# A change to a kernel

A Trainium2 kernel in raw Bass for eight cores. Each change is traced through the code before it is run; then its result is given, and at the end why.

## The inputs

From the reference program:

~~~python
kernel_name = 'mk_seq_postln_d1_jaxref_2048_ff2b0a'
def setup_inputs(seed: int = 0):
    np.random.seed(seed)
    _w = jnp.asarray
    def _L0_attn_setup():
        import jax, jax.numpy as jnp
        import numpy as np
        H = 16
        KVH = 4
        D = 128
        HID = 2048
        EPS = 1e-06
        GROUPS = H // KVH
        def elu_plus_one(x):
            return jax.nn.elu(x) + 1.0
        def _repeat_kv(x, b, s):
            x = x.reshape(b, s, KVH, 1, D)
            x = jnp.broadcast_to(x, (b, s, KVH, GROUPS, D))
            return x.reshape(b, s, H * D)
        def _split_heads(x, b, s, nh):
            return x.reshape(b, s, nh, D).transpose(0, 2, 1, 3)
        key = jax.random.key(seed)
        ks = jax.random.split(key, 8)
        s = 0.02
        return {'hidden_states': jax.random.normal(ks[0], (2, 4096, HID), jnp.float32), 'Wq': jax.random.normal(ks[1], (H * D, HID), jnp.float32) * s, 'bq': jnp.zeros((H * D,), jnp.float32), 'Wk': jax.random.normal(ks[2], (KVH * D, HID), jnp.float32) * s, 'bk': jnp.zeros((KVH * D,), jnp.float32), 'Wv': jax.random.normal(ks[3], (KVH * D, HID), jnp.float32) * s, 'bv': jnp.zeros((KVH * D,), jnp.float32), 'Wo': jax.random.normal(ks[4], (HID, H * D), jnp.float32) * s}
    _L0_attn_in = _L0_attn_setup()
    def _L0_ffn_setup():
        import jax, jax.numpy as jnp
        import numpy as np
        D_MODEL = 2048
        D_FF = 8192
        def absmean_quant(w):
            scale = jnp.mean(jnp.abs(w))
            mask = (jnp.abs(w) >= scale * 0.7).astype(w.dtype)
            return jnp.sign(w) * mask
        key = jax.random.key(seed)
        k_x, k_w1, k_w2 = jax.random.split(key, 3)
        x = jax.random.normal(k_x, (4, 4096, D_MODEL), dtype=jnp.float32)
        w1 = jax.random.normal(k_w1, (D_FF, D_MODEL), dtype=jnp.float32)
        b1 = jnp.zeros((D_FF,), dtype=jnp.float32)
        w2 = jax.random.normal(k_w2, (D_MODEL, D_FF), dtype=jnp.float32)
        b2 = jnp.zeros((D_MODEL,), dtype=jnp.float32)
        return {'x': x, 'w1': w1, 'b1': b1, 'w2': w2, 'b2': b2}
    _L0_ffn_in = _L0_ffn_setup()
    _d = {
        "L0_attn_hidden_states": _L0_attn_in["hidden_states"],
        "L0_attn_Wq": _L0_attn_in["Wq"],
        "L0_attn_bq": _L0_attn_in["bq"],
        "L0_attn_Wk": _L0_attn_in["Wk"],
        "L0_attn_bk": _L0_attn_in["bk"],
        "L0_attn_Wv": _L0_attn_in["Wv"],
        "L0_attn_bv": _L0_attn_in["bv"],
        "L0_attn_Wo": _L0_attn_in["Wo"],
        "L0_ffn_w1": _L0_ffn_in["w1"],
        "L0_ffn_b1": _L0_ffn_in["b1"],
        "L0_ffn_w2": _L0_ffn_in["w2"],
        "L0_ffn_b2": _L0_ffn_in["b2"],
    }
    _x0 = _d["L0_attn_hidden_states"]
    _d["L0_attn_hidden_states"] = jax.random.normal(jax.random.fold_in(jax.random.key(seed), 1), (4, 4096, 2048), dtype=_x0.dtype)
    del _x0
    return _d
~~~

## The kernel

This version passes the check below. Parts that the changes do not touch are left out, as marked.

~~~python
import contextlib
import numpy as np
import concourse.bass as bass
import concourse.mybir as mybir
from concourse.bass_utils import run_bass_kernel_spmd
F32 = mybir.dt.float32
BF16 = mybir.dt.bfloat16
FP8 = mybir.dt.float8e4
AF = mybir.ActivationFunctionType
ALU = mybir.AluOpType
EPS_ATTN = 1e-6
EPS_LN = 1e-5
# ... lines 13 to 16 left out
KB = 1024
# ... lines 18 to 29 left out
NU = 64
# ... lines 31 to 53 left out
WO_BANK = [7, 1, 2, 0]
CL_BANK = [[3, 1, 2, 0], [4, 7, 5, 6], [0, 1, 2, 3], [4, 5, 6, 7]]
F2_BANK = [[4, 5, 6, 7], [0, 1, 2, 3]]
THR1_ITEM = 30
# ... lines 58 to 64 stand in the diff
    es = contextlib.ExitStack()
    def din(name, shape):
        return nc.dram_tensor(name, shape, F32, kind="ExternalInput").ap()
    xb = din("xb", [8, 4, 128, 2048])
    xres = din("xres", [16, 128, 2048])
    wkh = din("wkh", [4, 128, 2048])
# ... lines 71 to 75 left out
    bq = din("bq", [128, 16])
    bk = din("bk", [128, 512])
    bv = din("bv", [128, 512])
    b1 = din("b1", [128, 64])
# ... lines 80 to 86 stand in the diff
    R3 = nc.alloc_sbuf_tensor("R3", [128, 32768], BF16)
    RW = nc.alloc_sbuf_tensor("RW", [128, 16384], BF16)
# ... lines 89 to 95 stand in the diff
    mbf, mbb, mb8 = MB.ap(), MB.bitcast(BF16).ap(), MB.bitcast(FP8).ap()
    mcf, mcb, mc8 = MC.ap(), MC.bitcast(BF16).ap(), MC.bitcast(FP8).ap()
    ident = nc.alloc_sbuf_tensor("ident", [128, 128], BF16).ap()
    kvsb = nc.alloc_sbuf_tensor("kvsb", [128, 512], BF16).ap()
    ksrep = nc.alloc_sbuf_tensor("ksrep", [128, 512], BF16).ap()
    bq_sb = nc.alloc_sbuf_tensor("bq_sb", [128, 16], F32).ap()
    bq1_sb = nc.alloc_sbuf_tensor("bq1_sb", [128, 16], F32).ap()
    b1_sb = nc.alloc_sbuf_tensor("b1_sb", [128, 64], F32).ap()
    stats = nc.alloc_sbuf_tensor("stats", [128, 8 * 24], F32).ap()
# ... lines 105 to 110 stand in the diff
    c_eps_ln = nc.alloc_sbuf_tensor("c_eps_ln", [128, 1], F32).ap()
    PBt = [nc.alloc_psum_tensor(f"PB{i}", [128, 512], F32) for i in range(8)]
    PB = [t.ap() for t in PBt]
# ... lines 114 to 118 left out
    def x_quarter(blk, q):
        base = r3 if blk < 4 else r1
        o = (blk % 4) * 8192 + q * 2048
        return base[:, o:o + 2048]
# ... lines 123 to 126 left out
    def stage(j):
        return maf[:, j * 2048:(j + 1) * 2048] if j < 2 else mbf[:, 0:2048]
# ... lines 129 to 131 left out
    bk1bc, bvbc = mbf[:, 2048:2560], mbf[:, 2560:3072]
# ... lines 133 to 171 left out
        base, o = (rw, 0) if g < 2 else (r1, 0)
# ... lines 173 to 175 left out
        base, o = (rw, 0) if half == 0 else (r1, 0)
# ... lines 177 to 184 left out
    def zt(i):
        return mcf[:, 2048 + (i % 2) * 512: 2048 + (i % 2 + 1) * 512]
    def w2q_sb(s, g, q):
        if s == 0 and g == 0 and q < W2_PRE:
            o = 2 * q * KB if q < 4 else (2 + 2 * q) * KB
            return mb8[:, o:o + 2 * KB]
        return r38[:, q * 2048:(q + 1) * 2048]
    def w_half_block(fc, hf):
        return w1q_sb(fc)[:, hf * 1024:(hf + 1) * 1024]
    def w_sum(j, i):
        o = (j % 2) * 5120 + i * 1024
        return rw8[:, o:o + 1024]
# ... lines 197 to 199 left out
    def xsum(P, i):
        o = (P * 3 + i) * 4096
        return r1[:, o:o + 4096]
    def tq(u, i):
# ... lines 204 to 212 stand in the diff
    def hid(fc, half):
        if half == 0:
            o = (24576 + fc * 512) if fc < 12 else (fc - 12) * 512 if fc < 60 else 30720 + (fc - 60) * 512
            return r1[:, o:o + 512]
        if fc < 32:
            return rw[:, fc * 512:(fc + 1) * 512]
        return r3[:, 16384 + (fc - 32) * 512: 16384 + (fc - 31) * 512]
    def hid_rows(a, b, half):
# ... lines 221 to 229 stand in the diff
        return stats[:, (c % 8) * 24:(c % 8 + 1) * 24]
    def sem(name):
# ... lines 232 to 240 stand in the diff
    d_wq = sems("d_wq", 3)
    d_wo = sems("d_wo", 2)
    d_yi, d_y, d_x1 = sems("d_yi", 3), sems("d_y", 3), sems("d_x1_", 3)
    d_w2s = sems("d_w2s", 2)
# ... lines 245 to 253 stand in the diff
    (v_init, v_kb, v_sk, v_sv, v_kvev, v_m, v_sq, v_at, v_y, v_bn, v_ag, v_x1, v_xb, v_thr,
     v_b, v_w1, v_w2, v_z, v_bz, v_ln, v_lt, v_bs, v_q, v_wk) = [
        sem(n) for n in ("v_init", "v_kb", "v_sk", "v_sv", "v_kvev", "v_m", "v_sq", "v_at", "v_y",
                         "v_bn", "v_ag", "v_x1", "v_xb", "v_thr", "v_b", "v_w1", "v_w2", "v_z",
                         "v_bz", "v_ln", "v_lt", "v_bs", "v_q", "v_wk")]
    a_e, a_abs, a_eq, a_l, a_r, a_x1T, a_ls, a_rs, a_h, a_c, a_ls2, a_rs2 = [
        sem(n) for n in ("a_e", "a_abs", "a_eq", "a_l", "a_r", "a_x1T", "a_ls", "a_rs", "a_h",
                         "a_c", "a_ls2", "a_rs2")]
    p_id, p_b2, p_bs, p_q = [sem(n) for n in ("p_id", "p_b2", "p_bs", "p_q")]
    M1, M4, M5, M6, M7, M2, M3 = range(1, 8)
    def n_m(u, i):
        return 7 * (u - NU_CL) + i
    C1, C4, C5 = 1, 2, 3
    def n_c(u, i):
        return 3 * (u - NU_CL) + i
    VF1, VF2, VH1, VF, VC21, VH2, VC12, VC22 = range(1, 9)
    def n_q(u, i):
        return 8 * (u - NU_CL) + i
# ... lines 272 to 274 left out
    def n_hs(j):
        return 16 * (j + 1)
    Q5, Q1, Q6, Q7, Q2 = range(1, 6)
    def n_qs(j, i):
        return 5 * (j - NU_CL // 2) + i
# ... lines 280 to 299 left out
    def w2_signal(r):
        return d_s7 if r < W2_PRE else (d_st[0], d_st[1], d_mc)[(r - W2_PRE) % 3]
    def w2_load_no(r):
        if r < W2_PRE:
# ... lines 304 to 323 stand in the diff
            e.dma_start(out=stage(w_slot(i)), in_=w_tile(i)).then_inc(d_st[w_slot(i)], 16)
        for i in range(NW_ATT):
            load_w(i)
# ... lines 327 to 373 left out
        load_w1(NFC - 1)
# ... lines 375 to 431 stand in the diff
        e.memset(ident, 1.0).then_inc(p_id)
        e.wait_ge(p_id, 1)
        e.affine_select(ident, ident, pattern=[[-1, 128]], compare_op=ALU.is_equal, fill=0.0,
                        base=0, channel_multiplier=1).then_inc(p_id)
        for blk in range(1, 8):
# ... lines 437 to 470 left out
        def sum_block(j, i):
# ... lines 472 to 478 left out
            else:
# ... lines 480 to 483 left out
                e.tensor_tensor(w_sum(j, k), x, y, op, saturate=False).then_inc(p_q)
        for i in (Q5, Q1, Q6, Q7, Q2):
            sum_block(2, i)
        for u in range(NU_CL, NU):
            j, P = u // 2, u % 2
# ... lines 489 to 543 stand in the diff
            e.wait_ge(v_sv, sc + 1)
            for h in range(4):
                ins = e.matmul(PB[4 + h][:, 0:129], sk_sb(sc)[:, h * 128:(h + 1) * 128],
# ... lines 547 to 549 left out
        def quarter(blk, q, w, done):
            for c in range(4):
                if q == 0 and w is wv_sb:
                    e.wait_ge(v_kb, 4 * blk + c + 1)
                elif q == 0 and blk == 1:
                    e.wait_ge(v_sv, c + 1)
                for dc in range(4 * q, 4 * q + 4):
                    ins = e.matmul(PB[c], x_oth(blk, dc)[:, c * 128:(c + 1) * 128], w(dc),
# ... lines 558 to 571 stand in the diff
            quarter(0, q, wv_sb, t_v)
        for q in range(4):
            e.wait_ge(d_xq[q], 16)
# ... lines 575 to 578 left out
        for sc in range(8, NSC):
            blk, cc = sc // 4, sc % 4
# ... lines 581 to 689 left out
        for u in range(NU_CL, NU):
# ... lines 691 to 730 left out
            if P == 0:
                e.wait_ge(p_q, n_qs(j, Q2))
            if not first:
                e.wait_ge(v_q, n_q(u - 1, VF))
            product(u, M2, w_sum(j, 4), xblk(P, 0, 0))
# ... lines 736 to 787 stand in the diff
        e.memset(c_eps_at, EPS_ATTN).then_inc(v_init)
        e.memset(c_eps_ln, EPS_LN).then_inc(v_init)
# ... lines 790 to 801 stand in the diff
            if 4 <= sc < 8:
                e.wait_ge(v_sk, sc - 3)
            elif sc >= 10:
                e.wait_ge(v_sk, sc - 1)
            e.tensor_tensor(kb1(sc), PB[bank], bk1bc, ALU.add).then_inc(v_kb)
# ... lines 807 to 966 left out
        for P in range(2):
# ... lines 968 to 1004 left out
        def evict_z(s, g, c):
            i = s * 32 + g * 8 + c
            e.wait_ge(t_z, i + 1)
            e.wait_ge(d_zt[i % 2], 16 * (i // 2 + 1))
            e.tensor_tensor(zt(i), PB[F2_BANK[c // 4][c % 4]], zt(i), ALU.add).then_inc(v_z)
            e.wait_ge(v_z, i + 1)
            e.bn_stats(st(c, g), zt(i)).then_inc(v_bz)
        def aggregate(s):
            e.wait_ge(v_bz, 32 * (s + 1))
            e.wait_ge(a_rs, NCH)
            for c in range(8):
                e.bn_aggr(mv[:, 2 * c:2 * c + 2], st_all(c)).then_inc(v_lt)
        for q in range(W2_PRE, 16):
# ... lines 1018 to 1027 stand in the diff
                for q in range(12, 16):
                    tern_w2(g + 1, q)
                for c in range(4):
# ... lines 1031 to 1065 stand in the diff
            e.wait_ge(d_st[j], N_W[i])
            e.activation(stage(j), stage(j), AF.Abs, accum_out=wsum[:, i:i + 1]).then_inc(a_abs)
# ... lines 1068 to 1079 left out
        def inverse(m):
# ... lines 1081 to 1084 left out
                e.wait_ge(v_sk, NSC)
# ... lines 1086 to 1092 stand in the diff
            if n >= 2:
                e.wait_ge(v_sq, n - 1)
            e.activation(eq(n), PB[n % 3], AF.Exp, bias=bq_sb[:, ic:ic + 1]).then_inc(a_eq)
# ... lines 1096 to 1134 left out
        def load_x1r(s, g, c):
            i = s * 32 + g * 8 + c
            if i == 0:
                for j in range(3):
                    e.wait_ge(d_x1[j], 16 * (6 if j == 0 else 5))
                e.wait_ge(v_thr, N_THR[2])
            if i >= 2:
                e.wait_ge(d_zs[i % 2], n_zst(i - 2))
                e.wait_ge(v_bz, i - 1)
            e.dma_start(out=zt(i), in_=x1s[s * 8 + c, :, g * 512:(g + 1) * 512]).then_inc(d_zt[i % 2], 16)
# ... lines 1145 to 1161 stand in the diff
                gelu(u, th, par, PB[CL_BANK[u][o]])
# ... lines 1163 to 1173 left out
        for u in range(NU_CL, NU):
# ... lines 1175 to 1194 left out
            e.wait_ge(v_q, n_q(u, VC21))
            gelu(u, 0, 1, tq(u, 1))
        store_hid(NU - 1, 0)
        e.wait_ge(v_q, n_q(NU - 1, VC12))
        gelu(NU - 1, 1, 0, tq(NU - 1, 2))
# ... lines 1200 to 1236 stand in the diff
        block.vector(vector_program)
# ... lines 1238 to 1265 left out
        b, half = c // 2, c % 2
# ... lines 1267 to 1280 left out
        b, half = c // 2, c % 2
        outp[b, half * 2048:(half + 1) * 2048, :] = res.results[c]["out"]
    return outp
~~~

## The check

Each version is built for the chip and then run in the instruction-level simulator with its race detector on. The run must end, and the outputs must be finite and agree with the reference within bounds. A version can fail by a data race, a semaphore race, a deadlock, NaN or inf, wrong values, a read of memory that it has not written, or a refusal by the build. The simulator fills memory that was never written with NaN and refuses most reads of bytes that still belong to an earlier tile.

## Change 1, to the kernel above

~~~diff
--- before.py
+++ after.py
@@ -58,7 +58,9 @@
 W1_PRE = 4
 PRE_ITEM = [48, 52, 56, 60]
 PRE2_QUAD = [40, 43, 46, 49, 52, 55, 58]
-LN_FIRST = 4
+NV = 8
+NSUM = 16
+SUM_MC = 20
 W2_PRE = 7
 def build_nc():
     nc = bass.Bass("TRN2", target_bir_lowering=False)
@@ -80,7 +82,9 @@
     b2 = din("b2", [128, 2048])
     out = nc.dram_tensor("out", [2048, 2048], F32, kind="ExternalOutput").ap()
     x1s = nc.dram_tensor("x1s", [16, 128, 2048], F32, kind="Internal").ap()
-    hd = nc.dram_tensor("hd", [2, 2, 128, 64 * 512], BF16, kind="Internal").ap()
+    hd = nc.dram_tensor("hd", [2, 128, 64 * 512], BF16, kind="Internal").ap()
+    hdc = nc.dram_tensor("hdc", [2, 4, 128, 64 * 128], BF16, kind="Internal").ap()
+    w2s = nc.dram_tensor("w2s", [2, 5, 128, 32 * 512], FP8, kind="Internal").ap()
     zs = nc.dram_tensor("zs", [16, 128, 2048], F32, kind="Internal").ap()
     w2qd = nc.dram_tensor("w2qd", [4, 128, 64 * 512], FP8, kind="Internal").ap()
     R1 = nc.alloc_sbuf_tensor("R1", [128, 32768], BF16)
@@ -89,7 +93,7 @@
     MA = nc.alloc_sbuf_tensor("MA", [128, 4096], F32)
     MB = nc.alloc_sbuf_tensor("MB", [128, 4096], F32)
     MC = nc.alloc_sbuf_tensor("MC", [128, 3072], F32)
-    r1, r1f = R1.ap(), R1.bitcast(F32).ap()
+    r1, r1f, r18 = R1.ap(), R1.bitcast(F32).ap(), R1.bitcast(FP8).ap()
     r3, r3f, r38 = R3.ap(), R3.bitcast(F32).ap(), R3.bitcast(FP8).ap()
     rw, rwf, rw8 = RW.ap(), RW.bitcast(F32).ap(), RW.bitcast(FP8).ap()
     maf, mab = MA.ap(), MA.bitcast(BF16).ap()
@@ -105,6 +109,9 @@
     mv = nc.alloc_sbuf_tensor("mv", [128, 16], F32).ap()
     lnv = nc.alloc_sbuf_tensor("lnv", [128, 8], F32).ap()
     rstd = nc.alloc_sbuf_tensor("rstd", [128, 8], F32).ap()
+    mv2 = nc.alloc_sbuf_tensor("mv2", [128, 16], F32).ap()
+    lnv2 = nc.alloc_sbuf_tensor("lnv2", [128, 8], F32).ap()
+    rstd2 = nc.alloc_sbuf_tensor("rstd2", [128, 8], F32).ap()
     thr = nc.alloc_sbuf_tensor("thr", [128, 8], F32).ap()
     c_none = nc.alloc_sbuf_tensor("c_none", [128, 1], F32).ap()
     c_eps_at = nc.alloc_sbuf_tensor("c_eps_at", [128, 1], F32).ap()
@@ -204,9 +211,11 @@
         o = 2560 + ((u % 2) * 4 + i) * 512
         return rwf[:, o:o + 512]
     def hb(P, half, par):
-        base, o = (rw, 13312) if P == 0 else (r1, 30720)
-        o += half * 1024 + par * 512
-        return base[:, o:o + 512]
+        if P == 1:
+            v = hb_half(1, half).rearrange("p (c two s) -> p c two s", c=4, two=2)
+            return v[:, :, par, :]
+        o = 13312 + half * 1024 + par * 512
+        return rw[:, o:o + 512]
     def hb_half(P, half):
         base, o = (rw, 13312) if P == 0 else (r1, 30720)
         return base[:, o + half * 1024: o + (half + 1) * 1024]
@@ -221,9 +230,36 @@
         base, o = (r1, (24576 + a * 512) if a < 12 else (a - 12) * 512 if a < 60 else 30720) if half == 0 else (
             (rw, a * 512) if a < 32 else (r3, 16384 + (a - 32) * 512))
         return base[:, o:o + (b - a) * 512]
-    def zre(c):
-        return stage(c % 3)
-    zbuf = stage
+    zre = mbf[:, 0:2048]
+    def w_blk(i):
+        if i == 1:
+            return r18[:, 0:16 * KB]
+        base, o = {2: (rw8, 0), 3: (r38, 0), 4: (rw8, 16), 5: (r38, 32), 6: (r38, 16), 7: (r38, 48)}[i]
+        return base[:, o * KB:(o + 16) * KB]
+    def h_slot(k):
+        if k < 6:
+            return r1[:, 8192 + k * 4096: 8192 + (k + 1) * 4096]
+        return mbb[:, 4096:8192] if k == 6 else mcb[:, 0:4096]
+    H_SLOT = [(2, 5, 6, 3, 0, 1, 4, 7)]
+    for v in range(1, NV):
+        p = H_SLOT[-1]
+        H_SLOT.append((p[1], p[4], p[5], p[2], p[7], p[0], p[3], p[6]))
+    def h_op(v, i):
+        return h_slot(H_SLOT[v][i - 1])
+    def z_sum(v, half, j):
+        o = half * 2048 + (v % 2 if v < 4 else 1) * 1024 + j * 512
+        return maf[:, o:o + 512]
+    def z_pair(v, half):
+        o = half * 2048 + (v % 2 if v < 4 else 1) * 1024
+        return maf[:, o:o + 1024]
+    def z_row(half):
+        return maf[:, half * 2048:(half + 1) * 2048]
+    def sum_in(n, l, k):
+        o = (n % 2) * 4 * KB + (2 * l + k) * KB
+        return mb8[:, o:o + KB]
+    def sum_out(n, k):
+        o = ((5 * n + k) % 4) * KB
+        return mb8[:, 10 * KB + o: 11 * KB + o] if n < SUM_MC else mc8[:, 8 * KB + o: 9 * KB + o]
     def st(c, g):
         return stats[:, (c % 8) * 24 + g * 6:(c % 8) * 24 + (g + 1) * 6]
     def st_all(c):
@@ -232,9 +268,9 @@
         return es.enter_context(nc.semaphore(name))
     def sems(name, n):
         return [sem(f"{name}{i}") for i in range(n)]
-    d_bq, d_b1, d_bk, d_bv, d_b2 = [sem(n) for n in ("d_bq", "d_b1", "d_bk", "d_bv", "d_b2")]
-    d_wk, d_wv, d_x0, d_xq = sems("d_wk", 4), sems("d_wv", 4), sems("d_x0_", 4), sems("d_xq", 4)
-    d_x = sems("d_x", 8)
+    d_con, d_b2 = sem("d_con"), sem("d_b2")
+    d_wk0, d_kx, d_wv, d_xq = sem("d_wk0"), sems("d_kx", 4), sems("d_wv", 4), sems("d_xq", 4)
+    d_x = {blk: sem(f"d_x{blk}") for blk in range(2, 8)}
     d_st = sems("d_st", 3)
     d_h = sems("d_h", 3)
     d_s7, d_mc = sem("d_s7"), sem("d_mc")
@@ -245,9 +281,10 @@
     d_hs = sems("d_hs", 4)
     d_ha, d_hb = sems("d_ha", 4), sems("d_hb", 4)
     d_zt, d_zs = sems("d_zt", 2), sems("d_zs", 2)
-    d_zl, d_o1, d_zb, d_o2 = sems("d_zl", 3), sems("d_o1_", 3), sems("d_zb", 3), sems("d_o2_", 3)
-    d_w2l = sems("d_w2l", 4)
-    d_o3 = sem("d_o3")
+    d_zl, d_o1, d_o2 = sem("d_zl"), sem("d_o1"), sems("d_o2_", 2)
+    d_sr, d_sw = sems("d_sr", 2), sems("d_sw", 4)
+    d_wl, d_xr, d_zo = sems("d_wl", 7), sems("d_xr", 4), sems("d_zo", 2)
+    v_ln2 = sem("v_ln2")
     t_k, t_v, t_kv, t_q, t_n, t_qk, t_wo, t_tr, t_thr, t_cl, t_m, t_w2, t_z = [
         sem(n) for n in ("t_k", "t_v", "t_kv", "t_q", "t_n", "t_qk", "t_wo", "t_tr", "t_thr",
                          "t_cl", "t_m", "t_w2", "t_z")]
@@ -304,20 +341,34 @@
             return 16 * (r + 1)
         j = (r - W2_PRE) % 3
         return 16 * ((N_ST[j] + 32 if j < 2 else 0) + (r - W2_PRE) // 3 + 1)
+    G5, G2, G1, G4, G3, G7, G6 = range(1, 8)
+    A11, A12, A22, A21 = range(4)
+    F_LAST = {G5: 2, G2: 4, G1: 6, G4: 8, G3: 10, G7: 11, G6: 12}
+    def n_f(v, i):
+        return n_m(NU - 1, M3) + 7 * v + i
+    def n_v(v, k):
+        return n_q(NU - 1, VC22) + 12 * v + k
+    S5, D12, S2, S1, D21 = range(1, 6)
+    def n_s(v, k):
+        return 8 + 5 * v + k
+    def n_sw(n, r):
+        return 16 * len(range(r, 5 * n, 4))
+    def f_bank(v, i):
+        return (7 * v + i + 3) % 8
     def n_zst(i):
         return 16 * (i // 2 + 1)
     def sync_program(e):
-        e.dma_start(out=stage(0), in_=wkh[0]).then_inc(d_wk[0], 16)
-        e.dma_start(out=bk1bc, in_=bk).then_inc(d_bk, 16)
-        e.dma_start(out=bvbc, in_=bv).then_inc(d_bv, 16)
-        e.dma_start(out=bq_sb, in_=bq).then_inc(d_bq, 16)
-        e.dma_start(out=b1_sb, in_=b1).then_inc(d_b1, 16)
+        e.dma_start(out=stage(0), in_=wkh[0]).then_inc(d_wk0, 16)
+        e.dma_start(out=bk1bc, in_=bk).then_inc(d_con, 16)
+        e.dma_start(out=bvbc, in_=bv).then_inc(d_con, 16)
+        e.dma_start(out=bq_sb, in_=bq).then_inc(d_con, 16)
+        e.dma_start(out=b1_sb, in_=b1).then_inc(d_con, 16)
         e.wait_ge(v_sk, 8)
         e.wait_ge(t_kv, 8)
-        def load_hid(P, half, a, b, signal):
-            e.wait_ge(d_hs[2 * P + half], n_hs((b - 1) // 2))
+        def load_hid(half, a, b, signal):
+            e.wait_ge(d_hs[half], n_hs((b - 1) // 2))
             e.dma_start(out=hid_rows(a, b, half),
-                        in_=hd[P, half, :, a * 512:b * 512]).then_inc(signal, 16)
+                        in_=hd[half, :, a * 512:b * 512]).then_inc(signal, 16)
         def load_w(i):
             if W_PREV[i] >= 0:
                 e.wait_ge(a_abs, W_PREV[i] + 1)
@@ -375,57 +426,93 @@
         load_w2(W2_PRE)
         load_w2(W2_PRE + 1)
         e.wait_ge(v_w2, W2_PRE)
-        load_hid(0, 0, 0, 12, d_ha[0])
+        load_hid(0, 0, 12, d_ha[0])
         e.wait_ge(t_m, n_m(62, M3))
-        load_hid(0, 0, 12, 36, d_ha[1])
+        load_hid(0, 12, 36, d_ha[1])
         e.wait_ge(t_m, n_m(63, M3))
         for r in range(W2_PRE + 2, W2_PRE + 5):
             load_w2(r)
-        load_hid(0, 0, 36, 60, d_ha[2])
+        load_hid(0, 36, 60, d_ha[2])
         for r in range(W2_PRE + 5, 15):
             load_w2(r)
         e.wait_ge(d_hs[2], n_hs(31))
         e.wait_ge(d_hs[3], n_hs(31))
-        load_hid(0, 0, 60, 64, d_ha[3])
+        load_hid(0, 60, 64, d_ha[3])
         e.wait_ge(v_q, n_q(63, VC22))
         e.wait_ge(a_h, n_h(63, H22))
         e.wait_ge(d_hs[1], n_hs(31))
-        load_hid(0, 1, 0, 16, d_hb[0])
+        load_hid(1, 0, 16, d_hb[0])
         load_w2(15)
         for i in range(1, 4):
             load_w2(15 + i)
-            load_hid(0, 1, 16 * i, 16 * i + 16, d_hb[i])
+            load_hid(1, 16 * i, 16 * i + 16, d_hb[i])
         for r in range(19, 64):
             load_w2(r)
+        def load_h(v, k):
+            half, kk = (0, 0, 1, 1)[k], (0, 1, 1, 0)[k]
+            dst = h_op(v, {A11: G3, A12: G7, A22: G4, A21: G6}[k])
+            e.dma_start(out=dst, in_=hdc[half, v % 4, :, kk * 4096:(kk + 1) * 4096]).then_inc(d_ha[k], 16)
+        def load_w(gp, i):
+            if i == G5:
+                src = w2qd[2 * gp + 1, :, 16384:32768]
+            elif i == G2:
+                src = w2qd[2 * gp, :, 0:16384]
+            else:
+                src = w2s[gp, {G1: 0, G4: 1, G3: 2, G6: 3, G7: 4}[i]]
+            e.dma_start(out=w_blk(i), in_=src).then_inc(d_wl[i - 1], 16)
         e.wait_ge(t_z, 28)
-        load_hid(1, 0, 0, 12, d_ha[0])
-        load_hid(1, 0, 12, 36, d_ha[1])
-        load_hid(1, 0, 36, 60, d_ha[2])
-        load_hid(1, 0, 60, 64, d_ha[3])
-        def reload_w2(g, qt):
-            if qt < 3:
-                e.wait_ge(t_w2, 15 * (3 + g) + 4 * (qt + 1))
-            else:
-                e.wait_ge(t_z, 8 * (4 + g))
-            e.dma_start(out=r38[:, qt * 8192:(qt + 1) * 8192],
-                        in_=w2qd[g, :, qt * 8192:(qt + 1) * 8192]).then_inc(d_w2l[qt], 16)
+        for k in (A11, A12, A22, A21):
+            load_h(0, k)
         e.wait_ge(d_w2s[0], 16 * 32)
         e.wait_ge(d_w2s[1], 16 * 32)
-        for qt in range(4):
-            reload_w2(0, qt)
-        for i in range(4):
-            load_hid(1, 1, 16 * i, 16 * i + 16, d_hb[i])
-        for g in range(1, 4):
-            for qt in range(4):
-                reload_w2(g, qt)
-        for j in range(3):
-            e.wait_ge(d_o2[j], 16 * (3 if j < 2 else 2))
-        e.wait_ge(d_o3, 16)
+        load_w(0, G5)
+        e.wait_ge(t_w2, 45 + 4)
+        load_w(0, G2)
+        for r in range(4):
+            e.wait_ge(d_sw[r], n_sw(NSUM, r))
+        e.wait_ge(t_w2, 45 + 8)
+        load_w(0, G1)
+        load_w(0, G4)
+        e.wait_ge(t_w2, 45 + 12)
+        load_w(0, G3)
+        e.wait_ge(t_z, 32)
+        load_w(0, G7)
+        load_w(0, G6)
+        for v in range(1, NV):
+            if v == 1:
+                e.wait_ge(v_w2, 64)
+            else:
+                e.wait_ge(t_m, n_f(v - 2, G6))
+            load_h(v, A11)
+            e.wait_ge(t_m, n_f(v - 1, G5))
+            load_h(v, A12)
+            if v == 4:
+                load_w(1, G5)
+                e.wait_ge(t_m, n_f(3, G2))
+                load_w(1, G2)
+            e.wait_ge(t_m, n_f(v - 1, G1))
+            load_h(v, A22)
+            e.wait_ge(t_m, n_f(v - 1, G4))
+            e.wait_ge(v_bs, n_s(v - 1, D21))
+            load_h(v, A21)
+            if v == 4:
+                for r in range(4):
+                    e.wait_ge(d_sw[r], n_sw(2 * NSUM, r))
+                load_w(1, G1)
+                load_w(1, G4)
+                for i in (G3, G7, G6):
+                    e.wait_ge(t_m, n_f(3, i))
+                    load_w(1, i)
+        e.wait_ge(v_ln2, 9)
+        e.dma_start(out=out[1920:2048, 1024:2048], in_=z_row(1)[:, 1024:2048]).then_inc(d_o2[1], 16)
+        e.wait_ge(d_o2[0], 16 * 4)
+        e.wait_ge(d_o2[1], 16 * 5)
+        e.wait_ge(d_o1, 16 * 8)
     def gpsimd_program(e):
         for q in range(4):
             if q >= 1:
-                e.dma_start(out=rw[:, q * 2048:(q + 1) * 2048], in_=wkh[q]).then_inc(d_wk[q], 16)
-            e.dma_start(out=x_quarter(0, q), in_=xb[0, q]).then_inc(d_x0[q], 16)
+                e.dma_start(out=rw[:, q * 2048:(q + 1) * 2048], in_=wkh[q]).then_inc(d_kx[q], 16)
+            e.dma_start(out=x_quarter(0, q), in_=xb[0, q]).then_inc(d_kx[q], 16)
         for q in range(4):
             e.dma_start(out=rw[:, 8192 + q * 2048: 8192 + (q + 1) * 2048],
                         in_=wvh[q]).then_inc(d_wv[q], 16)
@@ -489,55 +576,47 @@
             if j + 1 < 32:
                 for i in (Q5,) if P == 0 else (Q1, Q6, Q7, Q2):
                     sum_block(j + 1, i)
-        def store_w2(g, q):
-            e.wait_ge(v_w2, g * 16 + q + 1)
-            e.dma_start(out=w2qd[g, :, q * 2048:(q + 1) * 2048],
-                        in_=w2q_sb(0, g, q)).then_inc(d_w2s[g % 2], 16)
-        def store_z(s, g, c):
-            i = s * 32 + g * 8 + c
-            e.wait_ge(v_z, i + 1)
-            e.dma_start(out=zs[s * 8 + c, :, g * 512:(g + 1) * 512], in_=zt(i)).then_inc(d_zs[i % 2], 16)
-        for q in range(16):
-            store_w2(0, q)
-        for c in range(4):
-            store_z(0, 0, c)
-        for g in range(4):
-            if g < 3:
-                for q in range(12):
-                    store_w2(g + 1, q)
-            for c in range(4, 8):
-                store_z(0, g, c)
-            if g < 3:
-                for q in range(12, 16):
-                    store_w2(g + 1, q)
-                for c in range(4):
-                    store_z(0, g + 1, c)
-        e.wait_ge(d_zs[0], 16 * 16)
-        e.wait_ge(d_zs[1], 16 * 16)
-        e.wait_ge(d_w2s[0], 16 * 32)
-        e.wait_ge(d_w2s[1], 16 * 32)
-        e.wait_ge(t_z, 32)
-        for c in range(3):
-            e.dma_start(out=zre(c), in_=zs[c]).then_inc(d_zl[c], 16)
+        def load_piece(n):
+            gp, p = n // NSUM, n % NSUM
+            if p == 0:
+                for r in range(2):
+                    e.wait_ge(d_w2s[r], 256 * (gp + 1))
+            for l in range(2):
+                src = w2qd[2 * gp + l].rearrange("p (k c) -> p k c", k=2)[:, :, p * 1024:(p + 1) * 1024]
+                o = (n % 2) * 4 * KB + l * 2 * KB
+                e.dma_start(out=mb8[:, o:o + 2 * KB].rearrange("p (k c) -> p k c", k=2),
+                            in_=src).then_inc(d_sr[n % 2], 16)
+        e.wait_ge(t_z, 8)
+        load_piece(0)
+        load_piece(1)
+        for n in range(2 * NSUM):
+            gp, p = n // NSUM, n % NSUM
+            b11, b12, b21, b22 = sum_in(n, 0, 0), sum_in(n, 1, 0), sum_in(n, 0, 1), sum_in(n, 1, 1)
+            e.wait_ge(d_sr[n % 2], 32 * (n // 2 + 1))
+            if n == SUM_MC:
+                e.wait_ge(d_zs[0], 16 * 16)
+                e.wait_ge(d_zs[1], 16 * 16)
+            for k, (x, y, op) in enumerate(((b11, b22, ALU.add), (b21, b11, ALU.subtract),
+                                            (b12, b22, ALU.subtract), (b11, b12, ALU.add),
+                                            (b21, b22, ALU.add))):
+                m = 5 * n + k
+                if m >= 4:
+                    e.wait_ge(d_sw[m % 4], 16 * (m // 4))
+                e.tensor_tensor(sum_out(n, k), x, y, op, saturate=False).then_inc(p_q)
+                e.wait_ge(p_q, n_qs(31, Q2) + m + 1)
+                e.dma_start(out=w2s[gp, k, :, p * 1024:(p + 1) * 1024],
+                            in_=sum_out(n, k)).then_inc(d_sw[m % 4], 16)
+            if n + 2 < 2 * NSUM:
+                load_piece(n + 2)
         for c in range(8):
+            if c >= 1:
+                e.wait_ge(d_o1, 16 * c)
+            else:
+                for r in range(2):
+                    e.wait_ge(d_zs[r], 16 * 16)
+            e.dma_start(out=zre, in_=zs[c]).then_inc(d_zl, 16)
             e.wait_ge(v_ln, c + 1)
-            e.dma_start(out=out[c * 128:(c + 1) * 128, :], in_=zre(c)).then_inc(d_o1[c % 3], 16)
-            if c + 3 < 8:
-                e.wait_ge(d_o1[c % 3], 16 * (c // 3 + 1))
-                e.dma_start(out=zre(c + 3), in_=zs[c + 3]).then_inc(d_zl[c % 3], 16)
-            if c == LN_FIRST - 1:
-                for k in range(4):
-                    store_z(1, 0, k)
-        for k in range(4, 8):
-            store_z(1, 0, k)
-        for g in range(1, 3):
-            for c in range(8):
-                store_z(1, g, c)
-        for c in range(8):
-            e.wait_ge(v_ln, 8 + c + 1)
-            n = 2048 if c < 7 else 1024
-            e.dma_start(out=out[1024 + c * 128: 1024 + (c + 1) * 128, 0:n],
-                        in_=zbuf(c % 3)[:, 0:n]).then_inc(d_o2[c % 3], 16)
+            e.dma_start(out=out[c * 128:(c + 1) * 128, :], in_=zre).then_inc(d_o1, 16)
     def tensor_program(e):
         def kv_products(sc):
             e.wait_ge(v_sk, sc + 1)
@@ -558,14 +637,11 @@
                                    start=(dc == 0), stop=(dc == 15))
                 if q == 3:
                     ins.then_inc(done)
-        e.wait_ge(d_wk[1], 16)
-        e.wait_ge(d_x0[1], 16)
+        e.wait_ge(d_kx[1], 32)
         for q in range(4):
             if q == 0:
                 e.wait_ge(v_wk, 1)
-            else:
-                e.wait_ge(d_wk[q], 16)
-            e.wait_ge(d_x0[q], 16)
+            e.wait_ge(d_kx[q], 32 if q else 16)
             quarter(0, q, wk_sb, t_k)
         for q in range(4):
             e.wait_ge(d_wv[q], 16)
@@ -736,52 +812,53 @@
             if not first:
                 e.wait_ge(v_q, n_q(u - 1, VH2))
             product(u, M3, w_half_block(2 * j, 0), xblk(P, 0, 1))
-        for s in range(2):
-            for g in range(4 if s == 0 else 3):
-                for P in range(2):
-                    p = s * 8 + 2 * g + P
-                    for q in range(16):
-                        if P == 0:
-                            if s == 0:
-                                e.wait_ge(v_w2, g * 16 + q + 1)
-                            elif q % 4 == 0:
-                                e.wait_ge(d_w2l[q // 4], 16 * (g + 1))
-                        if g == 0 and P == 0 and q in (0, 3, 9, 15):
-                            e.wait_ge(d_ha[(0, 3, 9, 15).index(q)], 16 * (s + 1))
-                        if g == 0 and P == 1 and q % 4 == 0:
-                            e.wait_ge(d_hb[q // 4], 16 * (s + 1))
-                        for j in range(4):
-                            fc = 4 * q + j
-                            for cc in range(4):
-                                if fc == 0:
-                                    if p >= 2:
-                                        e.wait_ge(v_z, 4 * (p - 2) + cc + 1)
-                                    elif p == 0:
-                                        e.wait_ge(a_c, n_c(63, C5))
-                                        e.wait_ge(v_q, n_q(63, VF2) if cc else n_q(62, VC22))
-                                    elif cc == 0:
-                                        e.wait_ge(v_q, n_q(63, VC22))
-                                ins = e.matmul(PB[F2_BANK[P][cc]], hid(fc, P)[:, cc * 128:(cc + 1) * 128],
-                                               w2q_sb(s, g, q)[:, j * 512:(j + 1) * 512],
-                                               start=(fc == 0), stop=(fc == 63))
-                                if fc == 63:
-                                    ins.then_inc(t_z)
-                        if P == 1 and q < 15:
-                            ins.then_inc(t_w2)
-        for c in range(8):
-            e.wait_ge(v_z, 48 + c + 1)
-            for q in range(16):
-                if c == 0 and q % 4 == 0:
-                    e.wait_ge(d_w2l[q // 4], 16 * 4)
-                for j in range(4):
-                    fc = 4 * q + j
-                    ins = e.matmul(PB[F2_BANK[c // 4][c % 4]],
-                                   hid(fc, c // 4)[:, (c % 4) * 128:(c % 4 + 1) * 128],
-                                   w2q_sb(1, 3, q)[:, j * 512:(j + 1) * 512],
-                                   start=(fc == 0), stop=(fc == 63))
-            ins.then_inc(t_z)
+        for g in range(4):
+            for P in range(2):
+                p = 2 * g + P
+                for q in range(16):
+                    if P == 0:
+                        e.wait_ge(v_w2, g * 16 + q + 1)
+                    if g == 0 and P == 0 and q in (0, 3, 9, 15):
+                        e.wait_ge(d_ha[(0, 3, 9, 15).index(q)], 16)
+                    if g == 0 and P == 1 and q % 4 == 0:
+                        e.wait_ge(d_hb[q // 4], 16)
+                    for j in range(4):
+                        fc = 4 * q + j
+                        for cc in range(4):
+                            if fc == 0:
+                                if p >= 2:
+                                    e.wait_ge(v_z, 4 * (p - 2) + cc + 1)
+                                elif p == 0:
+                                    e.wait_ge(a_c, n_c(63, C5))
+                                    e.wait_ge(v_q, n_q(63, VF2) if cc else n_q(62, VC22))
+                                elif cc == 0:
+                                    e.wait_ge(v_q, n_q(63, VC22))
+                            ins = e.matmul(PB[F2_BANK[P][cc]], hid(fc, P)[:, cc * 128:(cc + 1) * 128],
+                                           w2q_sb(0, g, q)[:, j * 512:(j + 1) * 512],
+                                           start=(fc == 0), stop=(fc == 63))
+                            if fc == 63:
+                                ins.then_inc(t_z)
+                    if P == 1 and q < 15:
+                        ins.then_inc(t_w2)
+        for v in range(NV):
+            for i in range(1, 8):
+                m = 7 * v + i - 1
+                if m < 8:
+                    e.wait_ge(v_z, 25 + m)
+                else:
+                    e.wait_ge(v_q, n_v((m - 8) // 7, F_LAST[(m - 8) % 7 + 1]))
+                if v % 4 == 0:
+                    e.wait_ge(d_wl[i - 1], 16 * (v // 4 + 1))
+                if i in (G4, G3):
+                    e.wait_ge(d_ha[A22 if i == G4 else A11], 16 * (v + 2))
+                else:
+                    e.wait_ge(v_bs, n_s(v, {G5: S5, G2: S2, G1: S1, G7: D12, G6: D21}[i]))
+                for f in range(32):
+                    ins = e.matmul(PB[f_bank(v, i)], h_op(v, i)[:, f * 128:(f + 1) * 128],
+                                   w_blk(i)[:, f * 512:(f + 1) * 512], start=(f == 0), stop=(f == 31))
+                ins.then_inc(t_m)
     def vector_program(e):
-        e.wait_ge(d_wk[0], 16)
+        e.wait_ge(d_wk0, 16)
         e.tensor_copy(rw[:, 0:2048], stage(0)).then_inc(v_wk)
         e.wait_ge(v_wk, 1)
         e.memset(c_none, -1.0).then_inc(v_init)
@@ -790,12 +867,12 @@
         e.memset(ones, 1.0).then_inc(v_init)
         for sc in (0, 1, 2, 3, 8, 9):
             e.memset(sv_sb(sc), 1.0).then_inc(v_init)
-        e.wait_ge(d_bk, 16)
+        e.wait_ge(d_con, 64)
         e.tensor_scalar(bk1bc, bk1bc, 1.0, None, ALU.add).then_inc(v_init)
-        e.wait_ge(d_bq, 16)
+        e.wait_ge(d_con, 64)
         e.tensor_scalar(bq1_sb, bq_sb, 1.0, None, ALU.add).then_inc(v_init)
         e.wait_ge(v_init, 12)
-        e.wait_ge(d_bv, 16)
+        e.wait_ge(d_con, 64)
         bv3 = bvbc.rearrange("p (h e) -> p h e", h=4)
         def add_bk(sc, bank):
             e.wait_ge(t_k, sc + 1)
@@ -1018,10 +1095,39 @@
             tern_w2(0, q)
         for c in range(4):
             evict_z(0, 0, c)
+        def h_sums(v, which):
+            a11, a12, a22, a21 = [h_op(v, i) for i in (G3, G7, G4, G6)]
+            for k in which:
+                e.wait_ge(v_bs, n_s(v, k) - 1)
+                if k == S5:
+                    e.wait_ge(d_ha[A11], 16 * (v + 2))
+                    e.wait_ge(d_ha[A12], 16 * (v + 2))
+                    if v >= 1:
+                        e.wait_ge(t_m, n_f(v - 1, G2))
+                    e.tensor_tensor(h_op(v, G5), a11, a12, ALU.add).then_inc(v_bs)
+                elif k == D12:
+                    e.wait_ge(d_ha[A22], 16 * (v + 2))
+                    e.tensor_tensor(a12, a12, a22, ALU.subtract).then_inc(v_bs)
+                elif k == S2:
+                    e.wait_ge(d_ha[A21], 16 * (v + 2))
+                    if v >= 1:
+                        e.wait_ge(t_m, n_f(v - 1, G3))
+                    e.tensor_tensor(h_op(v, G2), a21, a22, ALU.add).then_inc(v_bs)
+                elif k == S1:
+                    if v >= 1:
+                        e.wait_ge(t_m, n_f(v - 1, G7))
+                    else:
+                        for r in range(4):
+                            e.wait_ge(d_sw[r], n_sw(SUM_MC, r))
+                    e.tensor_tensor(h_op(v, G1), a11, a22, ALU.add).then_inc(v_bs)
+                else:
+                    e.tensor_tensor(a21, a21, a11, ALU.subtract).then_inc(v_bs)
         for g in range(4):
             if g < 3:
                 for q in range(12):
                     tern_w2(g + 1, q)
+            else:
+                h_sums(0, (S5, D12, S2, S1, D21))
             for c in range(4, 8):
                 evict_z(0, g, c)
             if g < 3:
@@ -1031,35 +1137,79 @@
                     evict_z(0, g + 1, c)
         aggregate(0)
         e.wait_ge(v_lt, 8)
-        e.wait_ge(a_rs2, 1)
-        for c in range(8):
-            e.wait_ge(d_zl[c % 3], 16 * (c // 3 + 1))
-            e.tensor_scalar(zre(c), zre(c), mv[:, 2 * c:2 * c + 1], rstd[:, c:c + 1],
+        def add(v, k, half, j, i, before, op=ALU.add):
+            z = z_sum(v, half, j)
+            if before:
+                e.wait_ge(v_q, n_v(v, before))
+            if op == ALU.add:
+                e.tensor_tensor(z, PB[f_bank(v, i)], z, op).then_inc(v_q)
+            else:
+                e.tensor_tensor(z, z, PB[f_bank(v, i)], op).then_inc(v_q)
+        def stats_of(v, k, half, j):
+            e.wait_ge(v_q, n_v(v, k))
+            e.bn_stats(st(half * 4 + v % 4, 2 * (v // 4) + j), z_sum(v, half, j)).then_inc(v_bz)
+        def wait_z(v, half):
+            if v < 4:
+                e.wait_ge(d_xr[2 * half + v % 2], 16 * (v // 2 + 1))
+            else:
+                e.wait_ge(d_xr[2 * half], 32 * (v - 2))
+        def finish(v, half):
+            c, n = half * 4 + v % 4, 2 * (v - 4) + half
+            e.wait_ge(v_bz, 32 + 4 * v + 3 + half)
+            e.bn_aggr(mv2[:, 2 * c:2 * c + 2], st_all(c)).then_inc(v_lt)
+            e.wait_ge(v_lt, 8 + n + 1)
+            e.wait_ge(a_rs2, 2 + n)
+            for o, w in ((0, 2048),) if n < 7 else ((0, 1024), (1024, 1024)):
+                zh = z_row(half)[:, o:o + w]
+                e.tensor_scalar(zh, zh, mv2[:, 2 * c:2 * c + 1], rstd2[:, c:c + 1],
+                                ALU.subtract, ALU.mult).then_inc(v_ln2)
+        def first_ln(c):
+            if c == 0:
+                e.wait_ge(a_rs2, 1)
+            e.wait_ge(d_zl, 16 * (c + 1))
+            e.tensor_scalar(zre, zre, mv[:, 2 * c:2 * c + 1], rstd[:, c:c + 1],
                             ALU.subtract, ALU.mult).then_inc(v_ln)
-            if c == LN_FIRST - 1:
-                for k in range(4):
-                    evict_z(1, 0, k)
-        for k in range(4, 8):
-            evict_z(1, 0, k)
-        for g in range(1, 3):
-            for c in range(8):
-                evict_z(1, g, c)
-        for c in range(8):
-            i = 56 + c
-            e.wait_ge(t_z, i + 1)
-            e.wait_ge(d_zb[c % 3], 32 * (c // 3 + 1))
-            zg = zbuf(c % 3)[:, 1536:2048]
-            e.tensor_tensor(zg, PB[F2_BANK[c // 4][c % 4]], zg, ALU.add).then_inc(v_z)
-            e.wait_ge(v_z, i + 1)
-            e.bn_stats(st(c, 3), zg).then_inc(v_bz)
-            e.wait_ge(v_bz, i + 1)
-            e.bn_aggr(mv[:, 2 * c:2 * c + 2], st_all(c)).then_inc(v_lt)
-            e.wait_ge(v_lt, 8 + c + 1)
-            e.wait_ge(a_rs2, 2 + c)
-            for o, n in ((0, 2048),) if c < 7 else ((0, 1024), (1024, 1024)):
-                zh = zbuf(c % 3)[:, o:o + n]
-                e.tensor_scalar(zh, zh, mv[:, 2 * c:2 * c + 1], rstd[:, c:c + 1],
-                                ALU.subtract, ALU.mult).then_inc(v_ln)
+        for v in range(NV):
+            nxt = v + 1 < NV
+            for half in range(2):
+                wait_z(v, half)
+            e.wait_ge(t_m, n_f(v, G5))
+            add(v, 1, 0, 0, G5, 0, ALU.subtract)
+            add(v, 2, 0, 1, G5, 0)
+            e.wait_ge(t_m, n_f(v, G2))
+            add(v, 3, 1, 0, G2, 0)
+            add(v, 4, 1, 1, G2, 0, ALU.subtract)
+            if nxt:
+                h_sums(v + 1, (S5, D12))
+            if v >= 4:
+                first_ln(2 * (v - 4))
+            e.wait_ge(t_m, n_f(v, G1))
+            add(v, 5, 0, 0, G1, 1)
+            add(v, 6, 1, 1, G1, 4)
+            e.wait_ge(t_m, n_f(v, G4))
+            add(v, 7, 0, 0, G4, 5)
+            add(v, 8, 1, 0, G4, 3)
+            stats_of(v, 8, 1, 0)
+            e.wait_ge(t_m, n_f(v, G3))
+            add(v, 9, 0, 1, G3, 2)
+            add(v, 10, 1, 1, G3, 6)
+            stats_of(v, 9, 0, 1)
+            if v >= 4:
+                first_ln(2 * (v - 4) + 1)
+            if nxt:
+                h_sums(v + 1, (S2,))
+            e.wait_ge(t_m, n_f(v, G7))
+            add(v, 11, 0, 0, G7, 7)
+            stats_of(v, 11, 0, 0)
+            if v >= 4:
+                finish(v, 0)
+            if nxt:
+                h_sums(v + 1, (S1, D21))
+            e.wait_ge(t_m, n_f(v, G6))
+            add(v, 12, 1, 1, G6, 10)
+            stats_of(v, 12, 1, 1)
+            if v >= 4:
+                finish(v, 1)
     def scalar_program(e):
         def abs_tile(i):
             j = w_slot(i)
@@ -1086,7 +1236,7 @@
             e.activation(rn(m), PB[5 + m % 2], AF.Ln, bias=c_eps_at).then_inc(a_l)
             e.wait_ge(a_l, m + 1)
             e.activation(rn(m), rn(m), AF.Exp, scale=-1.0).then_inc(a_r)
-        e.wait_ge(d_bq, 16)
+        e.wait_ge(d_con, 64)
         e.wait_ge(v_sk, NSC)
         for n, (ic, t) in enumerate(QORD):
             e.wait_ge(t_q, n + 1)
@@ -1145,17 +1295,23 @@
         def store_hid(u, half):
             j, P = u // 2, u % 2
             e.wait_ge(a_h, n_h(u, H21 if half == 0 else H22))
-            e.dma_start(out=hd[P, half, :, 2 * j * 512:(2 * j + 2) * 512],
-                        in_=hb_half(P, half)).then_inc(d_hs[2 * P + half], 16)
+            if P == 0:
+                e.dma_start(out=hd[half, :, 2 * j * 512:(2 * j + 2) * 512],
+                            in_=hb_half(P, half)).then_inc(d_hs[half], 16)
+            else:
+                e.dma_start(out=hdc[half, :, :, 2 * j * 128:(2 * j + 2) * 128].rearrange("c p f -> p c f"),
+                            in_=hb_half(P, half).rearrange("p (c f) -> p c f", c=4)).then_inc(d_hs[2 + half], 16)
         def gelu(u, half, par, src):
             j, P = u // 2, u % 2
             if j == 0 and P == 1:
                 e.wait_ge(p_b2, NCH)
             if j >= 1 and par == 0:
                 e.wait_ge(d_hs[2 * P + half], n_hs(j - 1))
+            if P == 1:
+                src = src.rearrange("p (c s) -> p c s", c=4)
             e.activation(hb(P, half, par), src, AF.Gelu,
                          bias=b1_sb[:, 2 * j + par:2 * j + par + 1]).then_inc(a_h)
-        e.wait_ge(d_b1, 16)
+        e.wait_ge(d_con, 64)
         for u in range(NU_CL):
             for o, (th, par) in enumerate(((0, 0), (0, 1), (1, 0), (1, 1))):
                 e.wait_ge(t_cl, 4 * u + o + 1)
@@ -1200,37 +1356,79 @@
         e.wait_ge(v_q, n_q(NU - 1, VC22))
         gelu(NU - 1, 1, 1, tq(NU - 1, 0))
         store_hid(NU - 1, 1)
+        def store_w2(g, q):
+            e.wait_ge(v_w2, g * 16 + q + 1)
+            e.dma_start(out=w2qd[g, :, q * 2048:(q + 1) * 2048],
+                        in_=w2q_sb(0, g, q)).then_inc(d_w2s[g % 2], 16)
+        def store_z(g, c):
+            i = g * 8 + c
+            e.wait_ge(v_z, i + 1)
+            e.dma_start(out=zs[c, :, g * 512:(g + 1) * 512], in_=zt(i)).then_inc(d_zs[i % 2], 16)
+        def turn_z(g, a):
+            for c in range(a, a + 4, 2):
+                store_z(g, c)
+                store_z(g, c + 1)
+                for i in range(g * 8 + c + 2, g * 8 + c + 4):
+                    if i < 32:
+                        load_x1r(0, i // 8, i % 8)
+        def load_xr(v, half):
+            if v < 2:
+                e.wait_ge(v_w2, 64)
+            else:
+                e.wait_ge(d_zo[half], 16 * (v - 1))
+                e.wait_ge(v_bz, 32 + 4 * (v - 2) + 3 + half)
+            e.dma_start(out=z_pair(v, half),
+                        in_=x1s[8 + half * 4 + v, :, 0:1024]).then_inc(d_xr[2 * half + v % 2], 16)
+        def load_xg(v, half):
+            c = 8 + half * 4 + v % 4
+            if v == 4:
+                e.wait_ge(d_zo[half], 16 * 4)
+                e.wait_ge(v_bz, 32 + 4 * 3 + 3 + half)
+            else:
+                e.wait_ge(d_o2[half], 16 * (v - 4))
+            e.dma_start(out=z_row(half)[:, 0:1024], in_=zs[c, :, 0:1024]).then_inc(d_xr[2 * half], 16)
+            e.dma_start(out=z_row(half)[:, 1024:2048], in_=x1s[c, :, 1024:2048]).then_inc(d_xr[2 * half], 16)
+        load_x1r(0, 0, 0)
+        load_x1r(0, 0, 1)
+        for q in range(16):
+            store_w2(0, q)
+        turn_z(0, 0)
         for g in range(4):
-            for c in range(8):
-                load_x1r(0, g, c)
+            if g < 3:
+                for q in range(12):
+                    store_w2(g + 1, q)
+            else:
+                for v in range(2):
+                    for half in range(2):
+                        load_xr(v, half)
+            turn_z(g, 4)
+            if g < 3:
+                for q in range(12, 16):
+                    store_w2(g + 1, q)
+                turn_z(g + 1, 0)
         rstd_all()
-        for g in range(3):
-            for c in range(8):
-                load_x1r(1, g, c)
-        for c in range(8):
-            if c == 0:
-                e.wait_ge(d_zs[0], 16 * 28)
-                e.wait_ge(d_zs[1], 16 * 28)
-                for j in range(3):
-                    e.wait_ge(d_o1[j], 16 * (3 if j < 2 else 2))
-            if c < 3:
-                e.dma_start(out=zbuf(c % 3)[:, 0:1536], in_=zs[8 + c, :, 0:1536]).then_inc(d_zb[c % 3], 16)
-                e.dma_start(out=zbuf(c % 3)[:, 1536:2048],
-                            in_=x1s[8 + c, :, 1536:2048]).then_inc(d_zb[c % 3], 16)
-        for c in range(8):
-            e.wait_ge(v_lt, 8 + c + 1)
-            e.wait_ge(v_ln, 8)
-            e.activation(lnv[:, c:c + 1], mv[:, 2 * c + 1:2 * c + 2], AF.Ln, bias=c_eps_ln).then_inc(a_ls2)
-            e.wait_ge(a_ls2, 2 + c)
-            e.activation(rstd[:, c:c + 1], lnv[:, c:c + 1], AF.Exp, scale=-0.5).then_inc(a_rs2)
-            if c + 3 < 8:
-                n = c + 3
-                e.wait_ge(d_o2[c % 3], 16 * (c // 3 + 1))
-                e.dma_start(out=zbuf(n % 3)[:, 0:1536], in_=zs[8 + n, :, 0:1536]).then_inc(d_zb[n % 3], 16)
-                e.dma_start(out=zbuf(n % 3)[:, 1536:2048],
-                            in_=x1s[8 + n, :, 1536:2048]).then_inc(d_zb[n % 3], 16)
-        e.wait_ge(v_ln, 17)
-        e.dma_start(out=out[1920:2048, 1024:2048], in_=zbuf(1)[:, 1024:2048]).then_inc(d_o3, 16)
+        for v in range(4):
+            for half in range(2):
+                e.wait_ge(v_q, n_v(v, 11 + half))
+                e.dma_start(out=zs[8 + half * 4 + v, :, 0:1024],
+                            in_=z_pair(v, half)).then_inc(d_zo[half], 16)
+                if v < 2:
+                    load_xr(v + 2, half)
+                elif v == 3:
+                    load_xg(4, half)
+        for v in range(4, NV):
+            for half in range(2):
+                c, n = half * 4 + v % 4, 2 * (v - 4) + half
+                e.wait_ge(v_lt, 8 + n + 1)
+                e.activation(lnv2[:, c:c + 1], mv2[:, 2 * c + 1:2 * c + 2], AF.Ln, bias=c_eps_ln).then_inc(a_ls2)
+                e.wait_ge(a_ls2, 2 + n)
+                e.activation(rstd2[:, c:c + 1], lnv2[:, c:c + 1], AF.Exp, scale=-0.5).then_inc(a_rs2)
+                e.wait_ge(v_ln2, n + 1)
+                w = 2048 if n < 7 else 1024
+                e.dma_start(out=out[1024 + c * 128: 1024 + (c + 1) * 128, 0:w],
+                            in_=z_row(half)[:, 0:w]).then_inc(d_o2[half], 16)
+                if v + 1 < NV:
+                    load_xg(v + 1, half)
     with nc.Block() as block:
         block.sync(sync_program)
         block.gpsimd(gpsimd_program)
~~~

### Trace

**Step 1, hunks.**
- Constants NV, NSUM, SUM_MC replace LN_FIRST.
- DRAM: hd loses its P axis. New hdc [2,4,128,8192] and w2s [2,5,128,16384].
- New view r18, and tiles mv2, lnv2, rstd2.
- hb for P=1 becomes a 3-D interleaved view.
- New w_blk, h_slot, H_SLOT, z_sum, sum_in, sum_out; zre is now MB 0..8 KB.
- Semaphores: d_con and d_kx merge older ones. New d_sr, d_sw, d_wl, d_xr, d_zo, v_ln2.
- Sync: load_h and load_w(gp,i).
- Gpsimd: store_w2/store_z removed, weight sums added, first-half output rewritten for the single zre.
- Tensor: the second half becomes seven products for each of 8 v.
- Vector: h_sums, adds, stats, finish.
- Scalar: takes the w2/z stores, residual loads and last output.

**Step 2, merged startup semaphores.** d_con has four DMAs, and every printed wait is 64, the total. d_kx[0] receives 16 (x only), d_kx[1..3] receive 32; the waits are `32 if q else 16`. No partial wait is printed.

**Step 3, algebra.** load_h gives A11=(half0,kk0), A12=(0,1), A22=(1,1), A21=(1,0). G5 is (A11+A12) with w2qd[2gp+1] upper half, B22. G2 is (A21+A22) with B11. G1 uses w2s 0 = b11+b22; G4 is A22 with b21-b11; G3 is A11 with b12-b22; G7 is (A12-A22) with w2s 4 = b21+b22; G6 is (A21-A11) with w2s 3 = b11+b12. The adds give C11=M1+M4-M5+M7, C12=M3+M5, C21=M2+M4, C22=M1-M2+M3+M6. This is Strassen, with correct signs. Ternary sums stay within -2..2.

**Step 4, hdc layout.** hb(1) puts element (c,par,s) at c*256+par*128+s. The store splits it into c of 256 and writes hdc columns 2j*128..+256. A matmul slice f*128 of a loaded block then takes fc=32*kk+f of column chunk c=v%4. Partitions remain dim 0 on the SBUF side, and the layouts agree.

**Step 5, PSUM.** f_bank for m=7v+i-1 is (m+4)%8. m=0: bank 4, waits v_z 25, eviction 24 from F2_BANK[0][0]=4. m=7 (v=1, G5): bank 3, v_z 32. m=8 is G2 of v=1, bank 4, and waits F_LAST[G5]=2 of v=0. The last, m=55, waits for product 47, v=6 G3, count 10. Each bank is drained first.

**Step 6, slots.** v=0: G5,G2,G1,G4,G3,G7,G6 = 2,5,6,3,0,1,4, spare 7. v=1: 5,0,1,6,7,2,3, spare 4. A12(1) goes to slot 2 after n_f(0,G5). A22(1) goes to slot 6 after n_f(0,G1). A21(1) goes to slot 3 after n_f(0,G4) and D21(0). S5 goes to 5 after G2, S2 to 0 after G3, S1 to 1 after G7. A11(2) goes to 4 after n_f(0,G6). Slot bytes are safe. Slot 6 is MB 8..16 KB, over sum_out's 10..14 KB; S1(0) waits d_sw for n_sw(20), exactly the pieces kept in MB.

**Step 7, weights.** G2 overwrites rw 0..16 KB (hid fc 0..15) after t_w2 49. G1 and G4 follow 53, G3 follows 57, G7 and G6 follow t_z 32. d_w2s 512 covers the tile stores. For gp=1 each block waits for its v=3 product, and d_sw waits for all 32 pieces.

**Step 8, d_w2s at 256.** Could g=2 stores help meet d_w2s[0] >= 256? That depends on tern_w2's wait before overwriting g=0 tiles, which is left out. Nothing printed decides it.

**Step 9, residual rows.** load_xr(2) waits d_zo 16 and v_bz 35+half. load_xg(4) waits d_zo 64 and v_bz 47+half. For half 0 the needed stats are the second and third of the four of v=3, so 47 suffices. d_xr[2*half] stands at 32 after v=0,2, then 64, 96; the wait 32*(v-2) gives 64 at v=4 and 160 at v=7. The final output has v_ln2 8 for the first 1024 columns and 9 for the sync copy.

**Step 10, cycles.** Vector's S1(0) precedes evictions 28..31 and needs gpsimd pieces below 20. Only n==20 waits on d_zs, so there is no loop. D12(v+1) precedes adding G1(v), but its load needs only the G1(v) product, whose bank was freed earlier. Scalar loads 2,3 follow stores 0,1, which need evictions already supplied. Progress continues.

**Step 11, sum_out at n=20.** Its destination changes to `mc8[:, 8 * KB + o: 9 * KB + o]`, MC 8..12 KB. zt(i) is mcf from 2048: even i at 8..10 KB, odd i at 10..12 KB. Who last uses zt(31)? The addition increments v_z to 32, then `e.bn_stats(st(c, g), zt(i)).then_inc(v_bz)` reads it on VectorE, completing as v_bz 32. The scalar store waits only `v_z, i + 1`, concurrently with that read, and ends by raising d_zs[1] to 256.
Gpsimd waits d_zs[0] and d_zs[1] at 256, then writes m=100.. . m=102 has o=2 KB, landing on MC 10..11 KB inside zt(31). Does another wait bring v_bz? Its others are d_sr, d_sw, p_q, d_w2s and t_z 8. d_sw and p_q come from its own work; d_w2s comes from tile stores issued before the last z stores. None depends on v_bz 32. Bn_stats for zt(30) precedes addition 31, but bn_stats for zt(31) follows it. The overwrite is thus unordered with a VectorE read. By contrast, load_x1r guards the same reuse with `v_bz, i - 1`. In time the store's roughly 2 µs makes corruption improbable; the ordering is still absent.

**Step 12, d_ha[A11].** load_h(2,A11) waits n_f(0,G6). Must load_h(1,A11) have landed? Its first consumer is S5(1), waiting d_ha >= 48. G6(0) waits only v_z 31, D21(0) and its weights, so S5(1) may still be pending. Increments of load 2 can then mix into the wait for 48; the Trainium skill's DMA page warns of two in-flight DMAs sharing one semaphore, whose engine increments can fill the earlier count. The other three loads are ordered through S5, S1 or D21. This is a possible semaphore race later than step 11.

**Step 13, weighing.** Arithmetic, banks, slots and cycles hold. Two ordering gaps remain: the zt(31) read against gpsimd's write at n=20, and the A11 count from v=2. The first is met earlier and is an unordered pair of SBUF accesses on every schedule, although timing usually separates them. The forecast is a data race, with a pass possible if the detector judges only near-coincident accesses.

Verdict before the run: it fails with a data race (chance of passing: 32 in 100).

### Result

The version failed with a semaphore race.

~~~text
SemaphoreRace: SP (I-724) increments semaphore 149:d_ha0 from 32 to 48 and is not ordered after DVE (I-5304)'s wait for it >= 32, which can be met by SP (I-702) (incremented it to 32) and also by this update: on hardware the wait may pass after either.
~~~

## Trying a fix

Step 12 names this semaphore but starts at load 2; the message concerns load 1. `load_h(0, A11)` raises d_ha0 to 32, which DVE awaits in S5(0). `load_h(1, A11)` waits only for `v_w2` 64, and the ternary tiles that give it precede S5(0) on DVE. So SP's increment to 48 follows neither the wait nor the counted increments. For v >= 2, `n_f(v - 2, G6)` likewise does not order S5(v-1). Before each A11 load the repair must supply `v_bs` at `n_s(v - 1, S5)`, which also proves the previous load landed, so the G3 waits are covered. A12, A22 and A21 already have such an order. The separate gap of step 11 is closed too: gpsimd waits for `v_bz` 32 before writing over zt(31).

~~~diff
--- before.py
+++ after.py
@@ -484,4 +484,5 @@
             else:
                 e.wait_ge(t_m, n_f(v - 2, G6))
+            e.wait_ge(v_bs, n_s(v - 1, S5))
             load_h(v, A11)
             e.wait_ge(t_m, n_f(v - 1, G5))
@@ -595,4 +596,5 @@
             e.wait_ge(d_sr[n % 2], 32 * (n // 2 + 1))
             if n == SUM_MC:
+                e.wait_ge(v_bz, 32)
                 e.wait_ge(d_zs[0], 16 * 16)
                 e.wait_ge(d_zs[1], 16 * 16)
~~~

S5(v-1) waits for the previous A11 load, so its `v_bs` count orders the next increment. It needs only loads that SP issued earlier, so SP cannot block itself. The `v_bz` wait stands after pieces 0 to 19, all that S1(0) needs, so evictions 28 to 31 can proceed and no cycle forms. The counts match. The remaining risk is another fault in the large rewrite, such as a wait in the left-out `tern_w2`, that the first report hid. Chance of passing: 77 in 100.

The patched version passed the check.

The run confirms that no fault which the check reports is left (not run on a chip). The `v_bs` wait cures the race: it orders each A11 load behind S5 of the trip before. It gives up starting that load before S5(v-1). The `v_bz` wait closes step 11's gap by the printed waits, but no message named that gap and no run tested either hunk alone.

## Why change 1 failed

A later increment is safe against a wait when it is ordered after that wait, or after the increments that the wait counted. Before the change, the printed second `load_hid(1, 0, 0, 12, d_ha[0])` stood behind `e.wait_ge(t_z, 28)`. TensorE takes its only printed wait for that semaphore's previous count at g == 0, before it raises `t_z` that far.

The TensorE waits for G3 and G4 may stay. G3's next increment now follows S5, which saw the counted load land. G4's follows the G1 product, which needs S1 and, before it, D12, and D12 waited for the same A22 count.

On a chip: the Trainium skill's DMA page says that two DMAs in flight on one semaphore can fill an earlier count. SP never waits for the first A11 load before it issues the second, so this is permitted; between them SP waits for the last four first-half products (`t_z` 29 to 32), which makes an overlap improbable (not run).

The trace in hindsight. Step 12 had the right semaphore and rule but began at `load_h(2,A11)` and the wait for 48. The first trip, whose own guard is only `e.wait_ge(v_w2, 64)`, was skipped, though the diff prints it as a special case.

Step 13 ranked the zt(31) overlap first. Yet the run reported the v=1 pair, and it too is unordered on every schedule. Step 11's gap looks real from the printed waits. No message names it, and the patched version closes it with a wait of its own, so the runs do not show whether the detector would have reported it.

Step 5 also miscounts: m=55 waits for G7 of v=6, count 11, not G3's 10.

To carry over. When loads in a loop reuse one DMA semaphore, check for each trip, the specially guarded first one above all, that the next load is issued only after every engine's wait for the previous count, or after the increments which that wait counted.
